# A change to a kernel

A Trainium2 kernel in raw Bass. Each change is traced through the code before it is run; then its result is given, and at the end why.

## The inputs

The reference program's inputs, by name, type and shape:

~~~text
x: float32 [6250, 128]
src: int32 [200000]
dst: int32 [200000]
edge_weight: float32 [200000]
L0_gnn_weight: float32 [3, 128, 128]
L0_gnn_w_ih: float32 [384, 128]
L0_gnn_w_hh: float32 [384, 128]
L0_gnn_b_ih: float32 [384]
L0_gnn_b_hh: float32 [384]
L1_gnn_W0: float32 [128, 128]
L1_gnn_b0: float32 [128]
L1_gnn_W1: float32 [128, 128]
L1_gnn_b1: float32 [128]
L1_gnn_W2: float32 [128, 128]
L1_gnn_b2: float32 [128]
~~~

## The kernel

This version passes the check below. Parts that the changes do not touch are left out, as marked.

~~~python
from contextlib import ExitStack
import concourse.bass as bass
from concourse import mybir
F32 = mybir.dt.float32
I32 = mybir.dt.int32
I16 = mybir.dt.int16
F16 = mybir.dt.float16
BF16 = mybir.dt.bfloat16
ALU = mybir.AluOpType
ACT = mybir.ActivationFunctionType
P = 128
N_NODES = 6250
N_EDGES = 200000
# ... lines 14 to 22 left out
TILES = -(-N_NODES // P)
NODES = TILES * P
# ... lines 25 to 27 left out
GW = NODES // GROUPS
SUB = GW // 4
PARTS = GW // SUB
STRIPS = NODES // SUB
WIDE = TILES + 1
ROW = TILES * SUB
# ... lines 34 to 44 left out
RUN_LENGTHS = [RUN, RUN, RUN, RUN // 2]
RUN_STARTS = [0, RUN, 2 * RUN, 3 * RUN]
RUNS = len(RUN_LENGTHS)
REST = RUN_PAIRS - (RUNS - 1) * P
assert 2 * REST == P
ROUNDS = sum(RUN_LENGTHS)
SPAN_PAIRS = 112
# ... lines 52 to 58 left out
WIN = 2
SLOTS = P
SHARE = SLOTS // WIN
OWN = SHARE - 1
LANES = SPAN_PAIRS
GATHERS = NODES // WIN // LANES
WINDOWS = GATHERS * LANES
FOREIGN = P
LEAP = 336
REACH = 416
LEAPS = -(-N_EDGES // LEAP)
# ... lines 70 to 87 stand in the diff
OUT_CHUNKS = [(0, 3), (3, PT)]
Y_BANKS = [6, 7, 6, 7, 0, 1, 6, 7, 2, 3, 2, 3, 4, 5]
EB = 125
BLOCKS = N_EDGES // EB
CHUNK = 4
CHUNKS = [(c, min(CHUNK, TILES - c)) for c in range(0, TILES, CHUNK)]
NC = len(CHUNKS)
SECOND_BANKS = [1, 2, 3, 5] * 3 + [1]
THIRD_BANKS = [6, 7] * 6 + [6]
def gnn_program(nc, x, src, dst, firsts, nodes, edges, edge_weight, gnn_w, w_ih, w_hh, b_ih, b_hh,
                W0, b0, W1, b1, W2, b2, out):
    ctx = ExitStack()
    with ctx:
        def sb(name, shape, dt=F32):
            return ctx.enter_context(nc.sbuf_tensor(name, shape, dt))
# ... lines 103 to 123 left out
        xT = sb("xT", [P, NODES])
        shared = sb("shared", [P, NODES + 6 * GW])
        resT = shared[:, 0:NODES]
        def gate_buffer(i):
            return shared[:, NODES + i * GW:NODES + (i + 1) * GW]
        Y = sb("Y", [P, TILES, P])
        ring_flat = sb("ring", [P, (WIN * STRIPS_PER_GATHER + 1) * ROW])[:, :]
        ident = sb("ident", [P, P])
# ... lines 132 to 141 stand in the diff
        wcur, w_abs, w_row = (late[:, i * P:(i + 1) * P] for i in range(3))
        bih = sb("bih", [P, 3])
        bhh = sb("bhh", [P, 3])
        brz = sb("brz", [P, 2])
# ... lines 146 to 168 left out
        leap_f = sb("leap_f", [LANES, 1])
        leap_i = sb("leap_i", [LANES, 2], I32)
        leap_start = sb("leap_start", [LANES, 2])
        steps_in = sb("steps_in", [LANES, WIN])
# ... lines 173 to 178 stand in the diff
        run_covered = sb("run_covered", [P, 1])
        own_i = sb("own_i", [LANES, WIN, GATHERS], I32)
        own_tile = sb("own_tile", [LANES, WIN, GATHERS], I32)
        own_row = sb("own_row", [LANES, WIN, GATHERS], I32)
        own_key = sb("own_key", [LANES, WIN, GATHERS + 1])
        own_lo = sb("own_lo", [LANES, WIN, GATHERS + 1])
        ones = sb("ones", [P, 1])
        flag = sb("flag", [1, 1], I32)
# ... lines 187 to 189 left out
        dst_c = sb("dst_c", [EB, 1], I32)
        earlier = sb("earlier", [EB, EB])
        thresholds = sb("thresholds", [EB, STRIPS - 1])
        row_id = sb("row_id", [EB, 1])
        w_sum = sb("w_sum", [EB, 1])
        count = sb("count", [EB, 1])
# ... lines 196 to 204 stand in the diff
            v = shared[0:EB, i * EB:i * EB + width]
            return v if dt == F32 else v.bitcast(dt)
        src_r, dst_r = fallback(0, I32), fallback(1, I32)
        w_r, same, both, junk = (fallback(i) for i in range(2, 6))
        tjunk = fallback(6, F32, STRIPS - 1)
        ps = ctx.enter_context(nc.psum_tensor("ps", [P, 8, 512], F32))
# ... lines 211 to 213 left out
        s_xin = sem("s_xin")
# ... lines 215 to 223 left out
        s_setp = sem("s_setp")
        s_warm = sem("s_warm")
        s_pad = sem("s_pad")
        s_xt = sem("s_xt")
# ... lines 228 to 232 left out
        s_mkept = sem("s_mkept")
        s_mat = sem("s_mat")
# ... lines 235 to 275 left out
        s_cov = sem("s_cov")
        s_found = sem("s_found")
        s_flag = sem("s_flag")
# ... lines 279 to 289 left out
        s_cola = sem("s_cola")
# ... lines 291 to 311 left out
        s_fgate = sem("s_fgate")
        s_frz = sem("s_frz")
        s_fgv = sem("s_fgv")
        s_fn = sem("s_fn")
        s_slab_h = [sem(f"s_slab_h{i}") for i in range(2 * HALVES)]
        s_used_h = sem("s_used_h")
        s_act = sem("s_act")
        s_mark_dve = sem("s_mark_dve")
        s_mark_pool = sem("s_mark_pool")
# ... lines 321 to 327 stand in the diff
        KEY_STEPS = 6
        INDEX_STEPS = 3
# ... lines 330 to 342 stand in the diff
        SC_FIRST = 11
        STAT = 2 * PT + 2
        STAT1_AT = [0, 8, 18]
        STAT1 = 18
        LAST_ACT = 5
        DENSE = GROUPS - 2
# ... lines 349 to 360 left out
        def slab(s):
            h0, h1 = SLAB_TILES[s]
            at = (s + SLABS // 2) % SLABS * PARTS * SH * SUB
            return ring_flat[:, at:at + PARTS * (h1 - h0) * SUB].rearrange("p (u h c) -> p u h c", u=PARTS, c=SUB)
        def counts_slab(r, s):
            return ring_flat[:, counts_at[r]:counts_at[r] + counts_size].bitcast(F16)\
# ... lines 367 to 377 stand in the diff
        run_nodes = run_nodes.bitcast(I16)
        near = near[0:LANES, :].bitcast(I16).rearrange("p (b e) -> p b e", b=2)
        hot_lo = hot_lo.bitcast(BF16).rearrange("p (b w x) -> p b w x", b=BUFS, w=BATCH)
        hot = hot.bitcast(BF16).rearrange("p (b w k x) -> p b w k x", b=BUFS, w=BATCH, k=KINDS)
# ... lines 382 to 396 left out
        def values(par, kind, k, width):
            v = columns[:, par, kind, k * BATCH:(k + 1) * BATCH, :].rearrange("p w (o t) -> p w o t", o=1)
            return v.to_broadcast([P, BATCH, width // 2, 2])
# ... lines 400 to 406 stand in the diff
            return edges_now[:, par, :, 1:2].rearrange("p e o -> p (e o)")
        def nodes_of(par, d):
            return edges_now[:, par, d * SHARE:d * SHARE + OWN, 2:3].bitcast(I16)[:, :, 0:1].rearrange("p e o -> p (e o)")
# ... lines 410 to 418 stand in the diff
            return v.rearrange("p (q j d) -> p q d j", d=WIN, j=UNIT)
        def by_unit(v):
            return v.rearrange("p (q j d) -> p q j d", d=WIN, j=UNIT)
        Y_high = y_flat[:, 0:NODES // 2].bitcast(F16).rearrange("p (t f) -> p t f", f=P)
# ... lines 423 to 428 left out
        def tile_cols(t, n=1):
            return slice(t * P, (t + n) * P)
        block = ctx.enter_context(nc.Block())
        @block.sync
        def _(sp):
            sp.dma_start(firsts_s[:, :], firsts.rearrange("(o b) -> o b", o=1).to_broadcast([LANES, LEAPS]))\
              .then_inc(s_first, 16)
            sp.dma_start(gru_raw[:, 0:3, :], w_ih.rearrange("(c p) f -> p c f", p=P)).then_inc(s_in, 16)
            sp.dma_start(gru_raw[:, 3:6, :], w_hh.rearrange("(c p) f -> p c f", p=P)).then_inc(s_in, 16)
            for k, w in enumerate((W0, W1, W2)):
                sp.dma_start(w_raw[:, k, :], w).then_inc(s_in, 16)
            sp.dma_start(gw[:, :, :], gnn_w.rearrange("l i o -> i l o")).then_inc(s_in, 16)
            sp.wait_ge(s_wsrc, 2 * 16 * WIN)
            sp.wait_ge(s_pad, 1)
            sp.dma_start(Y[:, 0:FULL, :], x[0:FULL * P, :].rearrange("(t p) f -> p t f", p=P)).then_inc(s_xin, 16)
            sp.dma_start(Y[0:TAIL, FULL, :], x[FULL * P:N_NODES, :]).then_inc(s_xin, 16)
# ... lines 445 to 771 left out
        def _(pe):
# ... lines 773 to 948 left out
            def flip_sums(p, banks):
# ... lines 950 to 958 left out
                for bank, (k0, k1) in zip(banks, PAIR_CHUNKS):
                    for k in range(k0, k1):
                        mm = pe.transpose(ps[:, bank, (k - k0) * P:(k - k0 + 1) * P], xT[:, tile_cols(PT * p + k)],
                                          ident[:, :])
                mm.then_inc(s_flip0, 1)
            def first_messages(lo, hi):
                for c in range(lo, hi):
                    p, part = divmod(c, 2)
                    k0, k1 = PAIR_CHUNKS[part]
                    bank = Y_BANKS[c]
# ... lines 969 to 980 left out
                    for k in range(k0, k1):
                        mm = pe.matmul(ps[:, bank, (k - k0) * P:(k - k0 + 1) * P], xT[:, tile_cols(PT * p + k)], wcur[:, :],
                                       start=True, stop=True)
                    mm.then_inc(s_yp1, 1)
            def messages(l):
                pe.wait_ge(s_norm0, START + TILES)
                for j, (c, n) in enumerate(CHUNKS):
# ... lines 988 to 990 left out
                    for k in range(n):
                        mm = pe.matmul(ps[:, 2 + j % 6, k * P:(k + 1) * P], xT[:, tile_cols(c + k)],
# ... lines 993 to 998 left out
            def halves_of_group(l, i, par, parts, fresh=False):
                for s in parts:
                    h0, h1 = HALF_TILES[s]
                    pe.wait_ge(s_slab_h[HALVES * par + s], 16 * (PAIRS * l + i + 1))
                    for h in range(h0, h1):
# ... lines 1004 to 1010 left out
                        for part in (Y_high, Y_low):
                            mm = pe.matmul(ps[:, par, 0:GW], part[:, h, :], counts_slab(par, s)[:, :, h - h0, :],
                                           start=(h == 0 and part is Y_high), stop=(h == TILES - 1 and part is Y_low))
                    mm.then_inc(s_used_h, 1)
# ... lines 1015 to 1017 left out
            def flip_out(p, c):
# ... lines 1019 to 1022 left out
                for k in range(k0, k1):
                    mm = pe.transpose(ps[:, 4 + c, (k - k0) * P:(k - k0 + 1) * P], xT[:, tile_cols(PT * p + k)], ident[:, :])
                mm.then_inc(s_flip1, 1)
            def count_layers():
# ... lines 1027 to 1044 left out
                for i in range(PAIRS):
# ... lines 1046 to 1050 left out
                        count_group(l, i, 1)
                    else:
                        pe.wait_ge(s_act, l * GROUPS + 2 * i + 2)
                        halves_of_group(l, i, 1, (0,))
# ... lines 1055 to 1061 stand in the diff
                                      ident[0:LANES, 0:LANES])
# ... lines 1063 to 1073 stand in the diff
                                rhs = hot[slots, buf, w, 1 + part, 0:TILES]
                                sums = sums[:, 1, :]
                            mm = pe.matmul(sums, hot_lo[slots, buf, w, :], rhs,
                                           start=(part == 0), stop=(part == WPARTS - 1))
                mm.then_inc(s_bmm, 1)
            def add_tiles(slot, lo, hi):
                for h in range(lo, hi):
                    mm = pe.matmul(ps[:, AGG_BANK, 0:SPAN], Y[:, h, :],
                                   strip_w[:, bass.ds(slot, 1), :, h, :].rearrange("p o b c -> p (o b) c"),
# ... lines 1083 to 1118 stand in the diff
                    if k == FIRST_BATCH:
                        pe.wait_ge(s_fev, t)
                        pe.wait_ge(s_bev, EV * UNITS * (1 + BATCHES * t))
                    if k >= FIRST_BATCH:
                        lo, hi = (TILES * (k + e - FIRST_BATCH) // (BATCHES - FIRST_BATCH) for e in range(2))
                        add_tiles(slot, lo, hi)
            pe.wait_ge(s_in, 16 * N_IN)
            for j in range(12):
                raw = (gru_raw, w_raw, gw)[max(0, j // 3 - 1)][:, j if j < 6 else j % 3, :]
# ... lines 1128 to 1144 stand in the diff
            build_span(1, 1, None)
            pe.wait_ge(s_xt, NC)
            with pe.Fori(0, GATHERS // 2 - 1) as i:
                with pe.Fori(0, 2) as slot:
# ... lines 1149 to 1161 stand in the diff
            with pe.If(fits):
                second_gru_layer()
                last_gru_layer()
                count_layers()
            with pe.Else():
                fused_gates(GATHERS - 1)
                pe.wait_ge(s_fgv, START + GV * GATHERS)
# ... lines 1169 to 1184 left out
                for j, (c, n) in enumerate(CHUNKS):
                    pe.wait_ge(s_norm, GROUPS + -(-(c + n) * P // GW))
                    if j >= 4:
                        pe.wait_ge(s_outa, j - 3)
                    for k in range(n):
                        mm = pe.transpose(ps[:, 4 + j % 4, k * P:(k + 1) * P], xT[:, tile_cols(c + k)], ident[:, :])
                    mm.then_inc(s_outp, 1)
        @block.scalar
        def _(act):
# ... lines 1194 to 1200 left out
            act.activation(warm[:, :], eps_t[:, :], ACT.Sigmoid).then_inc(s_warm, 1)
# ... lines 1202 to 1205 left out
            def evac_runs(layer, group):
                bank = group - DENSE
# ... lines 1208 to 1250 left out
            def layer_norm(which):
                with act.Fori(0, GROUPS) as g:
                    act.wait_ge(s_cent, AHEAD + which * GROUPS + g + 1)
                    act.activation(group(y_flat, g), group(xT, g), ACT.Square).then_inc(s_sq, 1)
                act.wait_ge(s_var, which + 1)
                act.activation(y_flat[:, 0:GW], ps[:, 2, 0:GW], ACT.Sqrt, bias=eps_t[:, 0:1]).then_inc(s_std, 1)
# ... lines 1257 to 1260 left out
            def keep_norm(p, banks):
                act.wait_ge(s_stat0, STAT * (p + 1))
                for bank, (k0, k1) in zip(banks, PAIR_CHUNKS):
                    for k in range(k0, k1):
                        act.activation(res_tile(PT * p + k), ps[:, bank, (k - k0) * P:(k - k0 + 1) * P], ACT.Identity,
                                       bias=shifts[:, k:k + 1], scale=scales[:, bass.ds(PT * p + k, 1)]).then_inc(s_norm0, 1)
            def first_highs(lo, hi):
                for c in range(lo, hi):
                    p, part = divmod(c, 2)
                    act.wait_ge(s_yp1, c + 1)
                    act.wait_ge(s_stat0, STAT * (p + 1))
                    k0, k1 = PAIR_CHUNKS[part]
                    for k in range(k0, k1):
                        t = PT * p + k
                        act.activation(Y_high[:, t, :], ps[:, Y_BANKS[c], (k - k0) * P:(k - k0 + 1) * P], ACT.Copy,
# ... lines 1276 to 1282 stand in the diff
                take_chunks(1, 4, EARLY, SECOND_BANKS)
                keep_rows(0, 0, EARLY)
                take_chunks(1, EARLY, NC, SECOND_BANKS)
                keep_rows(0, EARLY, NC)
# ... lines 1287 to 1395 left out
                finish(PAIRS - 1, 1, k_end=LAST_ACT)
            def take_columns(t):
                act.wait_ge(s_colp, t + 1)
                act.activation(transposed, ps[:, COLUMN_BANK, 0:ROWS * LANES].rearrange("p (k w) -> p k w", k=ROWS), ACT.Copy)\
# ... lines 1400 to 1425 stand in the diff
                        fused_evac(n_gates)
                    if k == TRANSPOSE_AT:
# ... lines 1428 to 1434 stand in the diff
                    b, part = divmod(k, STRIP_BATCHES)
                    if part == 0:
                        act.wait_ge(s_sh[b], 16 * (t + 1))
# ... lines 1438 to 1446 stand in the diff
                return ps[:, bank, lo * P:hi * P].rearrange("p (c f) -> p c f", f=P)
            act.wait_ge(s_wtp, 1)
            act.activation(ih_turned, ps[:, 0, 0:3 * P], ACT.Copy).then_inc(s_wt, 1)
            act.activation(gw_turned, tiles_of(2, 1, 4), ACT.Copy).then_inc(s_wt, 1)
# ... lines 1451 to 1457 stand in the diff
                else:
                    act.activation(wT[:, 0:3, :], tiles_of(bank, 0, 3), ACT.Copy).then_inc(s_me, 1)
            take_columns(0)
            act.wait_ge(s_me, N_LAYERS)
# ... lines 1462 to 1475 stand in the diff
            fits = act.value_load(flag[0:1, 0:1], min_val=0, max_val=1)
            with act.If(fits):
                second_gru_layer()
# ... lines 1479 to 1485 stand in the diff
                with act.Fori(0, GROUPS) as g:
                    act.wait_ge(s_norm, g + 1)
                    act.activation(group(resT, g), group(xT, g), ACT.Copy).then_inc(s_res, 1)
# ... lines 1489 to 1504 left out
        def _(dve):
            dve.memset(Y[:, FULL, :], 0.0).then_inc(s_pad, 1)
            def take_node_major(layer):
                for j, (c, n) in enumerate(CHUNKS):
                    dve.wait_ge(s_yp, NC * layer + j + 1)
                    dve.tensor_copy(Y[:, c:c + n, :], ps[:, 6 + j % 2, 0:n * P].rearrange("p (c f) -> p c f", f=P))\
                       .then_inc(s_ye, 1)
            def mix(n):
# ... lines 1513 to 1515 left out
                dve.scalar_tensor_tensor(out=t_t, in0=ps[:, 5, 0:GW], scalar=bhh[:, 2:3], in1=r_t,
                                         op0=ALU.add, op1=ALU.mult).then_inc(s_gv, 1)
                dve.wait_ge(s_gv, START + GV * n + 1)
                dve.scalar_tensor_tensor(out=t_t, in0=ps[:, 4, 0:GW], scalar=bih[:, 2:3], in1=t_t,
                                         op0=ALU.add, op1=ALU.add).then_inc(s_gv, 1)
            def blend(n, g):
                xg = xT[:, bass.ds(g * GW, GW)]
                dve.wait_ge(s_n, START + n + 1)
                dve.tensor_tensor(xg, xg, n_t, ALU.subtract).then_inc(s_gv, 1)
                dve.wait_ge(s_gv, START + GV * n + 3)
# ... lines 1526 to 1738 left out
            def count_leaps(g):
# ... lines 1740 to 1744 left out
                dve.tensor_scalar(counted[:, :], firsts_s[:, :], bases[:, 0, bass.ds(g, 1)], 0.0, ALU.is_lt, ALU.add,
                                  accum_out=n_leaps[:, :]).then_inc(s_leap, 1)
            def count_steps(g, buf, use):
# ... lines 1748 to 1751 left out
                for d in range(WIN):
                    if not isinstance(g, int) or g or d:
                        dve.wait_ge(s_steps, WIN * g + d)
                    dve.tensor_scalar(counted[:, 0:REACH], near[:, buf, :], bases[:, d, bass.ds(g, 1)], 0.0, ALU.is_lt,
                                      ALU.add, accum_out=steps_in[:, d:d + 1]).then_inc(s_steps, 1)
# ... lines 1757 to 1775 left out
            def first_own():
                dve.tensor_copy(stage(weights_now), weights_of(0)).then_inc(s_own, 1)
# ... lines 1778 to 1780 left out
            def first_columns():
# ... lines 1782 to 1788 left out
                dve.wait_ge(s_cola, 1)
# ... lines 1790 to 1792 left out
                for p in range(WPARTS):
                    part = columns[:, 0, 2 + p:3 + p, :, :]
                    col_step(dve.tensor_copy(part, twice(rest).to_broadcast([P, 1, LANES, 2])))
                    if p < WPARTS - 1:
# ... lines 1797 to 1820 stand in the diff
                    if k == KEYS_AT:
                        dve.wait_ge(s_colp, t + 1)
                        make_keys(t + 1, 1 - par)
# ... lines 1824 to 1833 left out
                    dve.wait_ge(s_bmm, UNITS * (n + 1))
                    dve.tensor_tensor(in_pairs(hot[:, buf, :, 0, :]), every_window(iota_key, WIDE),
                                      values(par, 0, k, WIDE), ALU.is_equal).then_inc(s_hot, 1)
                    dve.tensor_tensor(in_pairs(hot_lo[:, buf, :, :]), every_window(iota_lo, P),
                                      values(par, 1, k, P), ALU.is_equal).then_inc(s_hot, 1)
                    dve.wait_ge(s_hot, HOT * n + 1)
                    for part in range(WPARTS):
                        dve.tensor_tensor(in_pairs(hot[:, buf, :, 1 + part, :]), in_pairs(hot[:, buf, :, 0, :]),
                                          values(par, 2 + part, k, WIDE), ALU.mult).then_inc(s_hot, 1)
# ... lines 1843 to 1848 left out
            dve.tensor_scalar(own_row[:, :, :], own_i[:, :, :], P - 1, None, ALU.bitwise_and).then_inc(s_key, 1)
            dve.wait_ge(s_key, 2)
            dve.tensor_scalar(own_key[:, :, real], own_tile[:, :, :], float(-FOREIGN), None, ALU.add).then_inc(s_key, 1)
# ... lines 1852 to 1862 left out
            dve.tensor_tensor(brz[:, :], bih[:, 0:2], bhh[:, 0:2], ALU.add).then_inc(s_brz, 1)
# ... lines 1864 to 1870 left out
            for run in range(RUNS):
                dve.wait_ge(s_run[run], 16)
                for d in range(WIN):
                    if run or d:
                        dve.wait_ge(s_runs, WIN * run + d)
                    dve.tensor_scalar(run_marks[:, 0:RUN_LENGTHS[run]], run_nodes[:, run_cols(run)], run_base[:, d, run:run + 1],
                                      0.0, ALU.is_equal, ALU.add, accum_out=run_found[:, d, run:run + 1]).then_inc(s_runs, 1)
            dve.tensor_reduce(covered[:, 0:1], found[:, :, real], mybir.AxisListType.XY, ALU.add).then_inc(s_found, 1)
            dve.tensor_reduce(covered[:, 1:2], found[:, :, 0:GATHERS - RUN_SPANS], mybir.AxisListType.XY, ALU.add).then_inc(s_found, 1)
# ... lines 1880 to 1886 stand in the diff
            fused_blend(GATHERS - 1)
            dve.wait_ge(s_fgv, START + GV * GATHERS)
            dve.wait_ge(s_flag, 1)
            fits = dve.value_load(flag[0:1, 0:1], min_val=0, max_val=1)
            with dve.If(fits):
# ... lines 1892 to 1896 left out
                dve.wait_ge(s_gv, START + GV * GROUPS)
                last_gru_layer()
                count_layers()
            with dve.Else():
# ... lines 1901 to 1904 left out
                dve.memset(ring_flat[:, 0:ROW], 0.0).then_inc(s_zfill, 1)
                with dve.Fori(0, BLOCKS) as b:
# ... lines 1907 to 1909 left out
                    done = [0]
                    def step(ins):
                        done[0] += 1
# ... lines 1913 to 1919 stand in the diff
                    for other, acc in ((w_r, w_sum), (both, count), (earlier, n_before)):
                        step(dve.tensor_tensor_reduce(junk, both, other[:, :], 1.0, 0.0, ALU.mult, ALU.add,
# ... lines 1922 to 1928 stand in the diff
                                           accum_out=strip))
                    step(dve.scalar_tensor_tensor(out=major, in0=strip, scalar=float(P), in1=lo_i[:, :],
# ... lines 1931 to 1937 stand in the diff
                    step(dve.scalar_tensor_tensor(out=minor, in0=hi_i[:, :], scalar=float(SUB), in1=col,
                                                  op0=ALU.mult, op1=ALU.add))
                    step(dve.tensor_scalar(rep, n_before[:, :], 0.0, None, ALU.is_gt))
# ... lines 1941 to 1953 left out
                with dve.Fori(0, N_LAYERS) as l:
                    dve.wait_ge(s_evac, FREE + (N_LAYERS + l) * GROUPS)
                    dve.tensor_copy(wcur[:, :], wT[:, bass.ds(6 + l, 1), :].rearrange("p o f -> p (o f)")).then_inc(s_cur, 1)
                    dve.tensor_copy(bcur[:, :], bg[:, bass.ds(l, 1)]).then_inc(s_cur, 1)
# ... lines 1958 to 1982 left out
~~~

## The check

Each version is built for the chip and then run in the instruction-level simulator with its race detector on. The run must end, and the outputs must be finite and agree with the reference within bounds. A version can fail by a data race, a semaphore race, a deadlock, NaN or inf, wrong values, a read of memory that it has not written, or a refusal by the build. The simulator fills memory that was never written with NaN and refuses most reads of bytes that still belong to an earlier tile.

## Change 1, to the kernel above

~~~diff
--- before.py
+++ after.py
@@ -70,18 +70,23 @@
 LAST_LEAP = (N_EDGES - REACH) // LEAP
 assert LAST_LEAP * LEAP + REACH == N_EDGES and REACH >= LEAP + SHARE
 AHEAD_SPANS = 4
-BATCH = 8
+BATCH = 14
 BUFS = 2
-UNIT = 4
-UNITS = BATCH // UNIT
+UNIT = BATCH
+UNIT_WINDOWS = [(0, 5), (5, 10), (10, 14)]
+UNIT_BANKS = [0, 2, 5]
+UNITS = len(UNIT_WINDOWS)
 WPARTS = 3
 KINDS = 1 + WPARTS
 SPAN = WIN * LANES
 STRIP_BATCHES = SUB // WIN // BATCH
 STRIPS_PER_GATHER = SPAN // SUB
 BATCHES = STRIPS_PER_GATHER * STRIP_BATCHES
-GATES_AT = 1
+RZ_GATES_AT, IH_GATES_AT = 1, 2
 FIRST_BATCH = 1
+TURNS = {4: [(0, 4), (1, 7)], 5: [(2, 4)], 6: [(3, 4), (4, 7)], 7: [(5, 4), (6, 7)], 8: [(7, 7)], 9: [(8, 7)],
+         10: [(9, 7)], 11: [(10, 7)], 12: [(11, 7)], 14: [(12, 7)]}
+X_KEPT_AT = 15
 PAIRS = GROUPS // 2
 PT = TILES // PAIRS
 PAIR_CHUNKS = [(0, 4), (4, PT)]
@@ -132,10 +137,11 @@
         aggS = [gate_buffer(0), gate_buffer(1)]
         r_t, z_t, t_t, n_t = (gate_buffer(i) for i in range(2, 6))
         w_raw = sb("w_raw", [P, N_LAYERS, P])
-        gru_raw = shared[:, NODES:NODES + 6 * P].rearrange("p (k f) -> p k f", f=P)
-        gw_turned = shared[:, NODES + 6 * P:NODES + 9 * P].rearrange("p (k f) -> p k f", f=P)
-        ih_turned = shared[:, NODES + 9 * P:NODES + 12 * P]
-        m_later = shared[:, NODES + 12 * P:NODES + 18 * P].rearrange("p (l f) -> p l f", l=2)
+        gru_raw = ring_flat[:, 0:6 * P].rearrange("p (k f) -> p k f", f=P)
+        gw_turned = ring_flat[:, 6 * P:9 * P].rearrange("p (k f) -> p k f", f=P)
+        ih_turned = ring_flat[:, 9 * P:12 * P]
+        m_later = ring_flat[:, 12 * P:18 * P].rearrange("p (l f) -> p l f", l=2)
+        assert 18 * P <= ROW
         wT = sb("wT", [P, 9, P])
         gw = sb("gw", [P, N_LAYERS, P])
         late = sb("late", [P, 3 * P])
@@ -173,6 +179,7 @@
         take_now = sb("take_now", [LANES, WIN], I32)
         found = sb("found", [LANES, WIN, GATHERS + 1])
         covered = sb("covered", [LANES, 2])
+        weights_stage = sb("weights_stage", [LANES, SLOTS])
         run_base = sb("run_base", [P, WIN, RUNS])
         run_take = sb("run_take", [P, RUNS], I32)
         run_found = sb("run_found", [P, WIN, RUNS])
@@ -196,9 +203,8 @@
         n_before = sb("n_before", [EB, 1])
         lo_i = sb("lo_i", [EB, 1], I32)
         hi_i = sb("hi_i", [EB, 1], I32)
-        eighth_i = sb("eighth_i", [EB, 1], I32)
         odd_i = sb("odd_i", [EB, 1], I32)
-        scal = sb("scal", [EB, 8])
+        scal = sb("scal", [EB, 9])
         part_i = sb("part_i", [EB, 2], I32)
         cell = sb("cell", [EB, 1], I32)
         def fallback(i, dt=F32, width=EB):
@@ -321,7 +327,7 @@
         s_mark_pe = sem("s_mark_pe")
         GV = 5
         EV = 2
-        BV = 23
+        BV = 25
         N_IN = 15
         N_CONST = 16
         AHEAD = 2
@@ -330,13 +336,13 @@
         OWN_TILES = 4
         COL_STEPS = 2 * WPARTS
         HOT = 2 + WPARTS
-        KEYS_AT, STEPS_AT, LEAPS_AT = 2, 4, 10
-        TRANSPOSE_AT = 8
-        FETCH_AT = 6, 9
-        X_AT = 8
-        NEAR_AT = 12
+        KEYS_AT, STEPS_AT, LEAPS_AT = 2, 3, 5
+        TRANSPOSE_AT = 5
+        FETCH_AT = 3, 5
+        NEAR_AT = 7
         OWN_STEPS = 3
-        RZ_AT, MIX_AT, TANH_AT, BLEND_AT = 2, 5, 5, 8
+        RZ_AT, MIX_AT, TANH_AT, BLEND_AT = 1, 4, 4, 6
+        GATE_PARTS = 2
         START = 1
         FREE = 2
         SC = 8
@@ -367,11 +373,14 @@
                 .rearrange("p (s u h c) -> p s u h c", s=HALVES, u=PARTS, h=HH)[:, s]
         y_flat = Y[:, :, :].rearrange("p t f -> p (t f)")
         ROWS = 3
-        widths = [ROWS * LANES, 2 * (2 + WPARTS) * LANES, 5 * SLOTS, 2 * 3 * SLOTS, BUFS * BATCH * P // 2,
-                  BUFS * BATCH * KINDS * WIDE // 2, 2 * REACH // 2, ROUNDS // 2]
+        FUSED_TILES = 5
+        widths = [ROWS * LANES, 2 * (2 + WPARTS) * LANES, 4 * SLOTS, 2 * 3 * SLOTS, 2 * REACH // 2, BUFS * BATCH * P // 2,
+                  BUFS * BATCH * KINDS * WIDE // 2, FUSED_TILES * SPAN]
         starts_at = [sum(widths[:i]) for i in range(len(widths) + 1)]
-        assert starts_at[-1] <= NODES
-        transposed, columns, stages, edges_now, hot_lo, hot, near, run_nodes = (shared[:, starts_at[i]:starts_at[i + 1]] for i in range(8))
+        assert starts_at[-1] <= NODES + 6 * GW
+        transposed, columns, stages, edges_now, near, hot_lo, hot, fused = (shared[:, starts_at[i]:starts_at[i + 1]] for i in range(8))
+        agg_span, r_span, z_span, t_span, n_span = (fused[:, i * SPAN:(i + 1) * SPAN] for i in range(FUSED_TILES))
+        run_nodes = gw.rearrange("p l f -> p (l f)")[:, 0:ROUNDS // 2]
         transposed = transposed.rearrange("p (k w) -> p k w", k=ROWS)
         columns = columns.bitcast(BF16).rearrange("p (b k w t) -> p b k w t", b=2, k=2 + WPARTS, t=2)
         edges_now = edges_now[0:LANES, :].rearrange("p (b e k) -> p b e k", b=2, k=3)
@@ -400,7 +409,7 @@
         def every_window(iota, width):
             return iota[:, :].rearrange("p (o x t) -> p o x t", o=1, t=2).to_broadcast([P, BATCH, width // 2, 2])
         def stage(i, dt=F32):
-            v = stages[0:LANES, i * SLOTS:(i + 1) * SLOTS]
+            v = weights_stage[:, :] if i == weights_now else stages[0:LANES, i * SLOTS:(i + 1) * SLOTS]
             return v if dt == F32 else v.bitcast(dt)
         key_now, lo_now, int_now, hits, weights_now = range(5)
         def weights_of(par):
@@ -410,9 +419,10 @@
         def sources_of(par):
             return edges_now[:, par, :, 0:1].rearrange("p e o -> p (e o)").bitcast(I32)
         def psum_unit(a):
-            return ps[:, 2 * a:2 * a + 2, 0:2 * TILES * UNIT].rearrange("p d (k j h) -> p d k j h", k=2, j=UNIT)
-        AGG_BANK, COLUMN_BANK, RZ_BANK, IH_BANK = 4, 5, 6, 7
-        agg_span = aggS[0][:, 0:SPAN]
+            w0, w1 = UNIT_WINDOWS[a]
+            return ps[:, UNIT_BANKS[a]:UNIT_BANKS[a] + WIN, 0:2 * TILES * (w1 - w0)]\
+                .rearrange("p d (k j h) -> p d k j h", k=2, j=w1 - w0)
+        AGG_BANK, COLUMN_BANK, GATE_BANK, COVER_BANK, END_RZ_BANK = 4, 7, 7, 5, 6
         def natural(v):
             return v.rearrange("p (q d j) -> p q j d", d=WIN, j=UNIT)
         def in_units(v):
@@ -1055,7 +1065,9 @@
                         flip_out(i, 0)
                         halves_of_group(l, i, 1, (1,))
                         flip_out(i, 1)
-            def slots_to_partitions(t):
+            def slots_to_partitions(t, n_gates=None):
+                if n_gates is not None:
+                    pe.wait_ge(s_fgv, START + GV * n_gates + 2)
                 pe.wait_ge(s_own, OWN_STEPS * (t + 1))
                 for kind, v in enumerate((key_now, lo_now, weights_now)):
                     mm = pe.transpose(ps[:, COLUMN_BANK, kind * LANES:(kind + 1) * LANES], stage(v),
@@ -1063,11 +1075,12 @@
                 mm.then_inc(s_colp, 1)
             def build_unit(n, buf, a):
                 pe.wait_ge(s_bev, EV * (UNITS * n + a + 1))
-                for w in range(a * UNIT, (a + 1) * UNIT):
+                w0, w1 = UNIT_WINDOWS[a]
+                for w in range(w0, w1):
                     for part in range(WPARTS):
                         for d in range(WIN):
                             slots = slice(d * SHARE, (d + 1) * SHARE)
-                            sums = psum_unit(a)[:, d, :, w % UNIT, :]
+                            sums = psum_unit(a)[:, d, :, w - w0, :]
                             if part == 0:
                                 rhs = hot[slots, buf, w, 0:2, 0:TILES]
                             else:
@@ -1083,36 +1096,51 @@
                                    start=(h == 0), stop=(h == TILES - 1))
                     if h == TILES - 1:
                         mm.then_inc(s_fagg, 1)
-            def fused_gates(n):
+            def fused_rz(n, bank):
                 xg = xT[:, bass.ds(n * SPAN, SPAN)]
                 pe.wait_ge(s_fev, START + n + 1)
                 pe.wait_ge(s_frz, START + 2 * n)
                 pe.wait_ge(s_fgv, START + GV * n)
                 for c in range(2):
-                    half = ps[:, RZ_BANK, c * SPAN:(c + 1) * SPAN]
+                    half = ps[:, bank, c * SPAN:(c + 1) * SPAN]
                     pe.matmul(half, wT[:, c, :], agg_span, start=True, stop=False)
-                    pe.matmul(half, wT[:, 3 + c, :], xg, start=False, stop=True)
-                pe.matmul(ps[:, IH_BANK, 0:SPAN], wT[:, 2, :], agg_span, start=True, stop=True)
-                pe.matmul(ps[:, IH_BANK, SPAN:2 * SPAN], wT[:, 5, :], xg, start=True, stop=True).then_inc(s_fgate, 1)
-            def turn_inputs(j):
-                c, n = CHUNKS[j]
-                if j == 0:
-                    pe.wait_ge(s_xin, 32)
-                if j >= 2:
-                    pe.wait_ge(s_xt, j - 1)
-                for h in range(c, c + n):
-                    mm = pe.transpose(ps[:, 6 + j % 2, (h - c) * P:(h - c + 1) * P], Y[:, h, :], ident[:, :])
-                mm.then_inc(s_setp, 1)
+                    mm = pe.matmul(half, wT[:, 3 + c, :], xg, start=False, stop=True)
+                mm.then_inc(s_fgate, 1)
+            def fused_ih(n, bank):
+                xg = xT[:, bass.ds(n * SPAN, SPAN)]
+                pe.matmul(ps[:, bank, 0:SPAN], wT[:, 2, :], agg_span, start=True, stop=True)
+                pe.matmul(ps[:, bank, SPAN:2 * SPAN], wT[:, 5, :], xg, start=True, stop=True).then_inc(s_fgate, 1)
+            def fused_gates(n):
+                fused_rz(n, END_RZ_BANK)
+                fused_ih(n, GATE_BANK)
+            def turn_inputs(n):
+                for j, bank in TURNS.get(n, []):
+                    if j == 0:
+                        pe.wait_ge(s_xin, 32)
+                    users = [i for turned in TURNS.values() for i, other in turned if other == bank and i < j]
+                    if users:
+                        pe.wait_ge(s_xt, users[-1] + 1)
+                    c, w = CHUNKS[j]
+                    for h in range(c, c + w):
+                        mm = pe.transpose(ps[:, bank, (h - c) * P:(h - c + 1) * P], Y[:, h, :], ident[:, :])
+                    mm.then_inc(s_setp, 1)
             def build_span(t, slot, n_gates):
                 pe.wait_ge(s_cola, t + 1)
                 for k in range(BATCHES):
                     n = BATCHES * t + k
-                    if isinstance(t, int) and n - X_AT < NC:
-                        turn_inputs(n - X_AT)
                     if k == TRANSPOSE_AT:
-                        slots_to_partitions(t + 1)
-                    if k == GATES_AT and n_gates is not None:
-                        fused_gates(n_gates)
+                        if isinstance(t, int):
+                            pe.wait_ge(s_xt, NC - 1)
+                        slots_to_partitions(t + 1, n_gates)
+                    if isinstance(t, int):
+                        if k == TRANSPOSE_AT + 1:
+                            pe.wait_ge(s_cola, t + 2)
+                        turn_inputs(n)
+                    if k == RZ_GATES_AT and n_gates is not None:
+                        fused_rz(n_gates, GATE_BANK)
+                    if k == IH_GATES_AT and n_gates is not None:
+                        pe.wait_ge(s_frz, START + 2 * n_gates + 2)
+                        fused_ih(n_gates, GATE_BANK)
                     pe.wait_ge(s_hot, HOT * (n + 1))
                     for a in range(UNITS):
                         build_unit(n, k % BUFS, a)
@@ -1128,17 +1156,19 @@
                 mm = pe.transpose(ps[:, j // 4, (j % 4) * P:(j % 4 + 1) * P], raw, ident[:, :])
             mm.then_inc(s_wtp, 1)
             pe.wait_ge(s_wt, 2)
-            for l, bank in enumerate((3, 6, 7)):
+            for l, bank in enumerate((3, 5, 6)):
                 pe.matmul(ps[:, bank, 0:3 * P], gw_turned[:, l, :], ih_turned, start=True, stop=True).then_inc(s_mp, 1)
             slots_to_partitions(0)
             pe.wait_ge(s_wt, 5)
             pe.wait_ge(s_me, N_LAYERS)
             pe.wait_ge(s_cola, 1)
             for k in range(BATCHES):
-                if k >= X_AT:
-                    turn_inputs(k - X_AT)
                 if k == TRANSPOSE_AT:
+                    pe.wait_ge(s_xt, 2)
                     slots_to_partitions(1)
+                if k == TRANSPOSE_AT + 1:
+                    pe.wait_ge(s_cola, 2)
+                turn_inputs(k)
                 pe.wait_ge(s_hot, HOT * (k + 1))
                 for a in range(UNITS):
                     build_unit(k, k % BUFS, a)
@@ -1149,13 +1179,13 @@
                     build_span(2 * i + slot + 2, slot, 2 * i + slot)
             pe.wait_ge(s_fev, GATHERS)
             pe.wait_ge(s_bev, EV * UNITS * (1 + BATCHES * GATHERS))
+            pe.wait_ge(s_cola, GATHERS + 1)
             add_tiles(0, 0, SH)
             fused_gates(GATHERS - 2)
-            pe.wait_ge(s_cola, GATHERS + 1)
             pe.wait_ge(s_found, 3)
-            pe.matmul(ps[0:1, COLUMN_BANK, 0:1], covered[:, 0:1], ones[0:LANES, :], start=True, stop=False)
-            pe.matmul(ps[0:1, COLUMN_BANK, 0:1], covered[:, 1:2], ones[0:LANES, :], start=False, stop=False)
-            pe.matmul(ps[0:1, COLUMN_BANK, 0:1], run_covered[:, :], ones[:, :], start=False, stop=True).then_inc(s_cov, 1)
+            pe.matmul(ps[0:1, COVER_BANK, 0:1], covered[:, 0:1], ones[0:LANES, :], start=True, stop=False)
+            pe.matmul(ps[0:1, COVER_BANK, 0:1], covered[:, 1:2], ones[0:LANES, :], start=False, stop=False)
+            pe.matmul(ps[0:1, COVER_BANK, 0:1], run_covered[:, :], ones[:, :], start=False, stop=True).then_inc(s_cov, 1)
             add_tiles(0, SH, TILES)
             pe.wait_ge(s_flag, 1)
             fits = pe.value_load(flag[0:1, 0:1], min_val=0, max_val=1)
@@ -1276,7 +1306,8 @@
                                        scale=scales[:, t:t + 1]).then_inc(s_yh, 1)
             def second_gru_layer():
                 take_chunks(1, 0, 3, SECOND_BANKS)
-                fused_sigmoids(GATHERS - 1)
+                fused_sigmoids(GATHERS - 1, END_RZ_BANK)
+                act.wait_ge(s_fgate, START + GATE_PARTS * GATHERS)
                 take_matrix(1)
                 take_chunks(1, 3, 4, SECOND_BANKS)
                 fused_tanh(GATHERS - 1)
@@ -1400,26 +1431,25 @@
                    .then_inc(s_cola, 1)
             def fused_evac(n):
                 act.wait_ge(s_fagg, n + 1)
-                act.wait_ge(s_fgate, START + n)
+                act.wait_ge(s_fgate, START + GATE_PARTS * n)
                 act.activation(by_unit(agg_span), natural(ps[:, AGG_BANK, 0:SPAN]), ACT.Copy).then_inc(s_fev, 1)
-            def fused_sigmoids(n):
-                act.wait_ge(s_fgate, START + n + 1)
+            def fused_sigmoids(n, bank):
+                act.wait_ge(s_fgate, START + GATE_PARTS * n + 1)
                 act.wait_ge(s_fgv, START + GV * n)
-                for c, to in enumerate((r_t, z_t)):
-                    act.activation(to[:, 0:SPAN], ps[:, RZ_BANK, c * SPAN:(c + 1) * SPAN], ACT.Sigmoid,
+                for c, to in enumerate((r_span, z_span)):
+                    act.activation(to, ps[:, bank, c * SPAN:(c + 1) * SPAN], ACT.Sigmoid,
                                    bias=brz[:, c:c + 1]).then_inc(s_frz, 1)
             def fused_tanh(n):
                 act.wait_ge(s_fgv, START + GV * n + 2)
-                act.activation(n_t[:, 0:SPAN], t_t[:, 0:SPAN], ACT.Tanh).then_inc(s_fn, 1)
+                act.activation(n_span, t_span, ACT.Tanh).then_inc(s_fn, 1)
             def evac_span(t, par, use, n_gates):
                 for k in range(BATCHES):
                     if isinstance(t, int):
-                        j = BATCHES * t + k - X_AT
-                        if 0 <= j < NC:
+                        for j, bank in TURNS.get(BATCHES * t + k, []):
                             c, n = CHUNKS[j]
                             act.wait_ge(s_setp, j + 1)
-                            act.activation(xT[:, tile_cols(c, n)], ps[:, 6 + j % 2, 0:n * P], ACT.Copy).then_inc(s_xt, 1)
-                        if j == NC:
+                            act.activation(xT[:, tile_cols(c, n)], ps[:, bank, 0:n * P], ACT.Copy).then_inc(s_xt, 1)
+                        if BATCHES * t + k == X_KEPT_AT:
                             act.wait_ge(s_xt, NC)
                             act.dma_start(x_keep, xT[:, :]).then_inc(s_keep, 16)
                     if n_gates is not None and k == 0:
@@ -1428,7 +1458,7 @@
                         act.wait_ge(s_colv, COL_STEPS * (t + 1))
                         take_columns(t + 1)
                     if n_gates is not None and k == RZ_AT:
-                        fused_sigmoids(n_gates)
+                        fused_sigmoids(n_gates, GATE_BANK)
                     if n_gates is not None and k == TANH_AT:
                         fused_tanh(n_gates)
                     n = BATCHES * t + k
@@ -1438,9 +1468,9 @@
                         act.wait_ge(s_sw[STRIPS_PER_GATHER * par + b], 16 * PIECES * (use + 1))
                     for a in range(UNITS):
                         act.wait_ge(s_bmm, UNITS * (BUFS + n) + a + 1)
-                        c0 = (part * UNITS + a) * UNIT * WIN
+                        c0, (w0, w1) = part * UNIT * WIN, UNIT_WINDOWS[a]
                         for kind, strip in enumerate((strip_h[:, b, :, :], strip_w[:, 1 - par, b, :, :])):
-                            act.activation(strip[:, :, c0:c0 + UNIT * WIN].rearrange("p h (d j) -> p d h j", d=WIN),
+                            act.activation(strip[:, :, c0:c0 + UNIT * WIN].rearrange("p h (d j) -> p d h j", d=WIN)[:, :, :, w0:w1],
                                            psum_unit(a)[:, :, kind, :, :].rearrange("p d j h -> p d h j"), ACT.Copy)\
                                .then_inc(s_bev, 1)
             def tiles_of(bank, lo, hi):
@@ -1451,7 +1481,7 @@
             act.activation(wT[:, 3:4, :], tiles_of(0, 3, 4), ACT.Copy).then_inc(s_wt, 1)
             act.activation(wT[:, 4:8, :], tiles_of(1, 0, 4), ACT.Copy).then_inc(s_wt, 1)
             act.activation(wT[:, 8:9, :], tiles_of(2, 0, 1), ACT.Copy).then_inc(s_wt, 1)
-            for l, bank in enumerate((3, 6, 7)):
+            for l, bank in enumerate((3, 5, 6)):
                 act.wait_ge(s_mp, l + 1)
                 if l:
                     act.activation(m_later[:, l - 1, :], ps[:, bank, 0:3 * P], ACT.Copy).then_inc(s_me, 1)
@@ -1462,14 +1492,14 @@
             act.dma_start(m_keep[0], wT[:, 0:3, :].rearrange("p c f -> p (c f)")).then_inc(s_mkept, 16)
             act.dma_start(m_keep[1:N_LAYERS].rearrange("l p f -> p l f"), m_later).then_inc(s_mkept, 16)
             evac_span(0, 0, 0, None)
+            act.wait_ge(s_mkept, 32)
             evac_span(1, 1, 0, None)
             act.wait_ge(s_brz, 1)
-            act.wait_ge(s_mkept, 32)
             with act.Fori(0, GATHERS // 2 - 1) as i:
                 for par in range(2):
                     evac_span(2 * i + 2 + par, par, i + 1, 2 * i + par)
             fused_evac(GATHERS - 2)
-            fused_sigmoids(GATHERS - 2)
+            fused_sigmoids(GATHERS - 2, END_RZ_BANK)
             fused_tanh(GATHERS - 2)
             fused_evac(GATHERS - 1)
             act.wait_ge(s_flag, 1)
@@ -1479,7 +1509,7 @@
                 last_gru_layer()
                 count_layers()
             with act.Else():
-                fused_sigmoids(GATHERS - 1)
+                fused_sigmoids(GATHERS - 1, END_RZ_BANK)
                 fused_tanh(GATHERS - 1)
                 gru_layers(0, N_LAYERS)
                 layer_norm(0)
@@ -1797,24 +1827,24 @@
                         col_step(dve.tensor_tensor(twice(rest), twice(rest), part[:, :, :, 0:1], ALU.subtract))
                 assert made[0] == COL_STEPS
             def fused_mix(n):
-                r, t = r_t[:, 0:SPAN], t_t[:, 0:SPAN]
-                dve.wait_ge(s_fgate, START + n + 1)
+                r, t = r_span, t_span
+                dve.wait_ge(s_fgate, START + GATE_PARTS * n + 2)
                 dve.wait_ge(s_fn, START + n)
                 dve.wait_ge(s_frz, START + 2 * n + 1)
-                dve.scalar_tensor_tensor(out=t, in0=ps[:, IH_BANK, SPAN:2 * SPAN], scalar=bhh[:, 2:3], in1=r,
+                dve.scalar_tensor_tensor(out=t, in0=ps[:, GATE_BANK, SPAN:2 * SPAN], scalar=bhh[:, 2:3], in1=r,
                                          op0=ALU.add, op1=ALU.mult).then_inc(s_fgv, 1)
                 dve.wait_ge(s_fgv, START + GV * n + 1)
-                dve.scalar_tensor_tensor(out=t, in0=ps[:, IH_BANK, 0:SPAN], scalar=bih[:, 2:3], in1=t,
+                dve.scalar_tensor_tensor(out=t, in0=ps[:, GATE_BANK, 0:SPAN], scalar=bih[:, 2:3], in1=t,
                                          op0=ALU.add, op1=ALU.add).then_inc(s_fgv, 1)
             def fused_blend(n):
                 xg = xT[:, bass.ds(n * SPAN, SPAN)]
                 dve.wait_ge(s_fn, START + n + 1)
-                dve.tensor_tensor(xg, xg, n_t[:, 0:SPAN], ALU.subtract).then_inc(s_fgv, 1)
+                dve.tensor_tensor(xg, xg, n_span, ALU.subtract).then_inc(s_fgv, 1)
                 dve.wait_ge(s_fgv, START + GV * n + 3)
                 dve.wait_ge(s_frz, START + 2 * n + 2)
-                dve.tensor_tensor(xg, xg, z_t[:, 0:SPAN], ALU.mult).then_inc(s_fgv, 1)
+                dve.tensor_tensor(xg, xg, z_span, ALU.mult).then_inc(s_fgv, 1)
                 dve.wait_ge(s_fgv, START + GV * n + 4)
-                dve.tensor_tensor(xg, xg, n_t[:, 0:SPAN], ALU.add).then_inc(s_fgv, 1)
+                dve.tensor_tensor(xg, xg, n_span, ALU.add).then_inc(s_fgv, 1)
             def hot_span(t, par, use, n_gates):
                 dve.wait_ge(s_colv, COL_STEPS * (t + 1))
                 for k in range(BATCHES):
@@ -1880,7 +1910,7 @@
             dve.wait_ge(s_runs, WIN * RUNS)
             dve.tensor_reduce(run_covered[:, :], run_found[:, :, :], mybir.AxisListType.XY, ALU.add).then_inc(s_found, 1)
             dve.wait_ge(s_cov, 1)
-            dve.tensor_scalar(flag[:, :], ps[0:1, COLUMN_BANK, 0:1], float(2 * N_EDGES), None, ALU.is_equal).then_inc(s_flag, 1)
+            dve.tensor_scalar(flag[:, :], ps[0:1, COVER_BANK, 0:1], float(2 * N_EDGES), None, ALU.is_equal).then_inc(s_flag, 1)
             fused_mix(GATHERS - 2)
             fused_blend(GATHERS - 2)
             fused_mix(GATHERS - 1)
@@ -1913,7 +1943,7 @@
                         ins.then_inc(s_bv, 1)
                         if done[0] < BV:
                             dve.wait_ge(s_bv, START + BV * b + done[0])
-                    strip, major, minor, col, rep, keep, m1, m2 = (scal[:, i:i + 1] for i in range(8))
+                    strip, major, minor, col, rep, keep, m1, m2, turn = (scal[:, i:i + 1] for i in range(9))
                     step(dve.tensor_scalar(same, src_r[:, :], src_c[:, 0:1], None, ALU.is_equal))
                     step(dve.scalar_tensor_tensor(out=both, in0=dst_r[:, :], scalar=dst_c[:, 0:1], in1=same,
                                                   op0=ALU.is_equal, op1=ALU.mult))
@@ -1922,7 +1952,6 @@
                                                       acc[:, :]))
                     step(dve.tensor_scalar(lo_i[:, :], src_c[:, :], P - 1, None, ALU.bitwise_and))
                     step(dve.tensor_scalar(hi_i[:, :], src_c[:, :], 7, None, ALU.logical_shift_right))
-                    step(dve.tensor_scalar(eighth_i[:, :], dst_c[:, :], WIN * UNIT - 1, None, ALU.bitwise_and))
                     step(dve.tensor_scalar(odd_i[:, :], dst_c[:, :], WIN - 1, None, ALU.bitwise_and))
                     step(dve.tensor_scalar(m1, dst_c[:, :], 1.0, None, ALU.mult))
                     step(dve.tensor_scalar(tjunk, thresholds[:, :], m1, 0.0, ALU.is_le, ALU.add,
@@ -1931,7 +1960,12 @@
                                                   op0=ALU.mult, op1=ALU.add))
                     step(dve.scalar_tensor_tensor(out=col, in0=strip, scalar=float(-SUB), in1=dst_c[:, :],
                                                   op0=ALU.mult, op1=ALU.add))
-                    step(dve.scalar_tensor_tensor(out=col, in0=eighth_i[:, :], scalar=-0.5, in1=col,
+                    step(dve.tensor_scalar(m1, col, float(SUB // (WIN * UNIT)), None, ALU.mult))
+                    step(dve.tensor_scalar(tjunk, thresholds[:, :], m1, 0.0, ALU.is_le, ALU.add,
+                                           accum_out=turn))
+                    step(dve.scalar_tensor_tensor(out=turn, in0=turn, scalar=float(-WIN * UNIT), in1=col,
+                                                  op0=ALU.mult, op1=ALU.add))
+                    step(dve.scalar_tensor_tensor(out=col, in0=turn, scalar=-0.5, in1=col,
                                                   op0=ALU.mult, op1=ALU.add))
                     step(dve.scalar_tensor_tensor(out=col, in0=odd_i[:, :], scalar=UNIT - 0.5, in1=col,
                                                   op0=ALU.mult, op1=ALU.add))
~~~

### Trace

1. Hunks in order.
   - Constants: BATCH 14, UNIT 14, windows (0,5),(5,10),(10,14) on banks 0, 2, 5; split gate points; TURNS; X_KEPT_AT 15.
   - gru_raw, gw_turned, ih_turned, m_later move from `shared` to `ring_flat`.
   - weights_stage is added; eighth_i goes, scal gets 9 columns; BV 23 to 25; batch points (KEYS_AT to BLEND_AT) change.
   - `shared` is relaid with five fused tiles; run_nodes moves onto `gw`.
   - psum_unit changes; columns and gates share bank 7; COVER_BANK 5, END_RZ_BANK 6.
   - PE: slot transposes, units, split gates, turns, end section.
   - ACT: evacuations, sigmoids, earlier s_mkept wait. DVE: mix, blend, flag, fallback column arithmetic.

2. Shapes. TILES = 49, NODES = 6272, GATHERS = 28, SPAN = 224. The 14 entries of Y_BANKS for two chunks per pair fit PAIRS = 7, so GROUPS = 14, GW = 448, SUB = 112. STRIP_BATCHES = 112/2/14 = 4 and BATCHES = 8. Eight batches of 14 windows cover 112 lanes.

3. `shared`. Widths 336, 1120, 512, 768, 416, 1792, 2800, 1120 sum to 8864, under NODES + 6*GW = 8960. stages needs only indices 0 to 3, because index 4 goes to weights_stage. The old widths without run_nodes sum to 5904 within 6272, so ROUNDS//2 is at most 368 and fits the 384 columns of gw. SBUF grows by about 512 bytes.

4. Does a unit fit a bank? 2*49*5 = 490 fp32, at most 512; the PSUM page of the Trainium skill gives 512. Banks are 0-1, 2-3, 5-6; bank 4 is the aggregate, bank 7 columns and gates. Groups within a bank run their three parts in sequence before the next window's `start`, so no open group loses its bits.

5. Strip columns. `c0 = part * UNIT * WIN` gives 0, 28, 56, 84; the view (d=2, j=14) cut at w0:w1 covers each column once. Source "p d h j" has the same counts. `natural` has q = 224/28 = 8, matching. The fallback computes c mod 28 as c - 28*count(thresholds <= 4c), then c - turn/2 + 13.5*odd, which maps 2j+d to 14d+j. Steps: one removed, three added, so 25 agrees with BV.

6. Setup banks. Transposes use banks 0 to 2, products 3, 5, 6, slots_to_partitions(0) bank 7. Before the first build PE waits for s_wt 5, s_me 3 and s_cola 1, so every one of these has been evacuated.

7. Could spans overwrite matrices in the ring? 18*128 = 2304 columns lie in row 0. evac_span(0, 0) writes `strip_w[:, 1 - par]`, slot 1, and evac_span(1, 1) slot 0. `act.wait_ge(s_mkept, 32)` now stands between them. The layout of strip_w and strip_h in the ring is left out; the placement of this wait fits slot 0 at the start. PE's reads of the raw weights precede s_mp, which ACT awaits.

8. Turns by hand.
   - n=4: chunk 0 to bank 4, chunk 1 to bank 7, free since s_cola 1.
   - n=5: PE waits s_xt 2, then writes columns(1) to bank 7; chunk 2 in bank 4 waits s_xt 1. ACT evacuated chunks 0 and 1 at its n=4, before needing anything from n=5. No cycle.
   - n=6: s_cola 2; chunk 3 waits s_xt 3, chunk 4 waits 2. ACT's take_columns(1) precedes its evacuation of batch 5, and PE has already issued that transpose.
   - n=7: chunk 5 waits 4, chunk 6 waits 5. n=8: chunk 7 waits s_xt 7, which also frees bank 4 before add_tiles at n=9.
   - n=13: s_xt 12 covers chunks 0 to 11; columns(2). n=14: s_cola 3, chunk 12. n=15: s_xt 13 and the store.

9. A middle span, t=10, n_gates=8, bank 7. s_cola 11 closes the column read. fused_rz at k=1 waits s_fgv 41, so mix(7) has read. ACT's fused_evac(8) at k=0 needs s_fagg 9, given in span 9, and s_fgate 17. Sigmoids wait s_fgate 18; PE at k=2 waits s_frz 19, then writes ih over the same bank. DVE's mix at k=4 waits s_fgate 19. At k=5 slots_to_partitions waits s_fgv 43, both mix reads. Could this circle? ACT's sigmoids precede its batch 1 evacuation, and PE issued rz before building batch 1. DVE needs s_bmm only two batches back. Tanh at ACT k=4 needs mix, which needs ih at PE k=2. Every edge points backwards.

10. Counters. build_unit needs s_bev 2*(3n+a+1), ACT s_bmm 3*(2+n)+a+1, DVE s_bmm 3*(n+1). These imply initial credits of 6 each. The priming lines are left out, but the printed uses all remain in terms of UNITS.

11. The end. PE waits s_fev 28, all s_bev, and s_cola 29 before ih(26) enters bank 7. Bank 6 for rz and bank 5 for coverage are free through s_bev. mix(26) waits s_fgate 1+52+2 = 55, met before the coverage matmul. For span 27 the new ACT wait is 1+2*28 = 57, both halves, before take_matrix(1) can replace weights that ih reads.

12. Fused tiles overlap the later gate buffers: n_t at 8512 covers t_span's tail and n_span. Could layer two write there while blend(27) reads? Layer-two gates need an aggregate over all nodes, including those blend(27) writes, so data order stands between. The PE wait that carries it is left out.

13. run_nodes on gw: could its load land before PE transposes gw? The load and its waits are left out and unchanged. Printed DVE reads come after all spans, and no printed code reads gw after setup. This remains the least certain point; the printed lines neither show a race nor exclude one. `gw.rearrange` on the handle rather than `gw[:, :, :]` follows the form `tensor.rearrange`.

14. Batch points keep their order: keys 2, steps 3, fetch 3, transpose 5, fetch 5, leaps 5, near 7; ties rest on waits or issue order left out.

15. No printed fault was found. The riskiest new access is the sharing of bank 7, closed by `pe.wait_ge(s_frz, START + 2 * n_gates + 2)` and the s_fgv wait in slots_to_partitions. The forecast is a pass; the remaining doubt is a race at run_nodes.

Verdict before the run: it passes the check (chance of passing: 69 in 100).

### Result

The version passed the check. It also gave the right result on a Trainium2 chip.

## Why change 1 passed

A near version failed with a data race:

~~~text
RaceCondition: Single-core race (core 0)
WRITE(wT) without proper synchronization with prior op READ(wT) which is PE instruction #20521, but this WRITE is only synchronized with PE instructions through #20520. The current op is SDMA packets on HWDGE queue of Activation (qActDynamicHW) engines 0,1,2,3,4,5,6,7,8,9,10,11,12,13,14,15 (#12 on engine 0).
Prior Instruction I-7305 :  PE Matmult out=[dt.float32@ps_set+3584:[[4096, 128], [1, 224]]] in=[dt.float32@shared_set+7744:[[8960, 128], [1, 224]], dt.float32@wT_set+256:[[1152, 128], [1, 128]]] start_tensor_calc=True stop_tensor_calc=True tile_size=(128, 128) tile_position=(0, 0) 
[cut]
~~~

From that version to this one:

~~~diff
--- before.py
+++ after.py
@@ -375,9 +375,9 @@
         ROWS = 3
         FUSED_TILES = 5
-        widths = [ROWS * LANES, 2 * (2 + WPARTS) * LANES, 4 * SLOTS, 2 * 3 * SLOTS, BUFS * BATCH * P // 2,
-                  BUFS * BATCH * KINDS * WIDE // 2, 2 * REACH // 2, FUSED_TILES * SPAN]
+        widths = [ROWS * LANES, 2 * (2 + WPARTS) * LANES, 4 * SLOTS, 2 * 3 * SLOTS, 2 * REACH // 2, BUFS * BATCH * P // 2,
+                  BUFS * BATCH * KINDS * WIDE // 2, FUSED_TILES * SPAN]
         starts_at = [sum(widths[:i]) for i in range(len(widths) + 1)]
         assert starts_at[-1] <= NODES + 6 * GW
-        transposed, columns, stages, edges_now, hot_lo, hot, near, fused = (shared[:, starts_at[i]:starts_at[i + 1]] for i in range(8))
+        transposed, columns, stages, edges_now, near, hot_lo, hot, fused = (shared[:, starts_at[i]:starts_at[i + 1]] for i in range(8))
         agg_span, r_span, z_span, t_span, n_span = (fused[:, i * SPAN:(i + 1) * SPAN] for i in range(FUSED_TILES))
         run_nodes = gw.rearrange("p l f -> p (l f)")[:, 0:ROUNDS // 2]
@@ -1308,4 +1308,5 @@
                 take_chunks(1, 0, 3, SECOND_BANKS)
                 fused_sigmoids(GATHERS - 1, END_RZ_BANK)
+                act.wait_ge(s_fgate, START + GATE_PARTS * GATHERS)
                 take_matrix(1)
                 take_chunks(1, 3, 4, SECOND_BANKS)
~~~

The place most easily broken is `take_matrix(1)` in `second_gru_layer`. `fused_gates` used to end in one `then_inc(s_fgate, 1)` on its last matmul, so the sigmoids' wait covered every read of `wT`. The split gives `fused_rz` and `fused_ih` an increment each, and `fused_sigmoids` now waits only for `START + GATE_PARTS * n + 1`, which for span 27 is 1 + 54 + 1 = 56. That proves the rz matmuls done, not ih.

The added `act.wait_ge(s_fgate, START + GATE_PARTS * GATHERS)` waits for 57, reached only when the last ih matmul has completed, before ACT goes on.

The near version lacks this line. Its message names a write of `wT` by a DMA on Activation's queue and PE #20521, while the write is ordered only through #20520. The read at `wT_set+256` is `wT[:, 2, :]`; the output at `ps_set+3584` is bank 7, column 0; the operand at `shared_set+7744` is `agg_span`. That is the first matmul of `fused_ih`. The body of `take_matrix` is left out, so its being the DMA is likely.

The near version also places `near` after `hot`; its message does not concern that difference. The rule, from the message, is that the write must be ordered after each earlier read. On the chip this version gave the right result; no chip run of the near version is shown.

The trace in hindsight. The forecast was right. Step 11 decided it: the ACT wait for 57 covers both halves before `take_matrix(1)`. Step 15 nevertheless named bank 7 as the riskiest access, while the near run failed on `wT`.

Step 14 is false: "Batch points keep their order". Step 1 counts `KEYS_AT` to `BLEND_AT` as batch points; the first `FETCH_AT` went from 6, after `MIX_AT` 5, to 3, before 4, and `LEAPS_AT` from 10, after `BLEND_AT` 8, to 5, before 6.

Steps 5 (values of `thresholds`), 7 (ring layout), 10 (priming), 12 (the PE wait) and 13 (the `run_nodes` load) rested on left-out lines. The pass settles the doubt over `run_nodes` on `gw` in the simulator's run.

To carry over. When one completion increment is split into two, recheck each later overwrite of the operands that relied on the old wait: here the wait on the first half no longer protected `wT`, which the second half still reads.
